# A change to a kernel

A Trainium2 kernel in raw Bass. Each change is traced through the code before it is run; then its result is given, and at the end why.

## The kernel

This version passes the check below. Parts that the changes do not touch are left out, as marked.

~~~python
from contextlib import ExitStack
import concourse.bass as bass
from concourse import mybir
F32 = mybir.dt.float32
BF16 = mybir.dt.bfloat16
F32R = mybir.dt.float32r
I32 = mybir.dt.int32
U32 = mybir.dt.uint32
ALU = mybir.AluOpType
# ... lines 10 to 19 stand in the diff
    E = small.shape[1] - 3 * D - 2
    H = w1T.shape[1] // E
    HC = H // P
    assert S == P and D == P and E == 8 and 4 * P <= 512 and H == 512
    G, TG = 2, B // 2
    TOK = B * S
    K2 = 2
    EPS = 1e-5
# ... lines 28 to 36 stand in the diff
        def sem(name):
            return ctx.enter_context(nc.semaphore(name))
        bank = [ctx.enter_context(nc.psum_tensor(f"bank{i}", [P, 512], F32)) for i in range(8)]
        x_sb = sb("x_sb", [P, B, D])
        ctxT_sb = sb("ctxT_sb", [P, B, C])
# ... lines 42 to 47 left out
        w1_sb = sb("w1_sb", [P, E * H])
        w3_sb = sb("w3_sb", [P, E * H])
        w2_sb = sb("w2_sb", [P, E * H])
        w_hi = [sb(f"w{k}_hi", [P, E * H], F32R) for k in (1, 3)]
        w_lo = [sb(f"w{k}_lo", [P, E * H], F32R) for k in (1, 3)]
        ident = sb("ident", [P, P])
        before = sb("before", [P, P], BF16)
        ones = sb("ones", [P, P], BF16)
# ... lines 56 to 74 stand in the diff
        kT = sb("kT", [P, B, C])
# ... lines 76 to 88 stand in the diff
        vexp = sb("vexp", [P, B])
        vden = sb("vden", [P, B])
        oh = sb("oh", [P, K2, B, E])
# ... lines 92 to 97 stand in the diff
        ov_end = sb("ov_end", [P, E])
        ov_total = sb("ov_total", [P, 1], I32)
        ov_passed = sb("ov_passed", [P, NOV, E])
        ov_before = sb("ov_before", [P, NOV, E])
        ov_expert = sb("ov_expert", [P, NOV])
# ... lines 103 to 106 left out
        ov_cnt = sb("ov_cnt", [P, NOV])
        ov_left = sb("ov_left", [P, NOV])
# ... lines 109 to 131 stand in the diff
        ps_s = [ps_s, ps_rank]
# ... lines 133 to 139 stand in the diff
        s_w1, s_w3, s_w2 = sem("s_w1"), sem("s_w3"), sem("s_w2")
        s_raw = sem("s_raw")
        s_const = sem("s_const")
        s_ones, s_zero, s_warm = sem("s_ones"), sem("s_zero"), sem("s_warm")
        s_empty, s_filled = sem("s_empty"), sem("s_filled")
        s_stat, s_mv, s_eps, s_rstd, s_xb = (sem(n) for n in ("s_stat", "s_mv", "s_eps", "s_rstd", "s_xb"))
        s_xn, s_x2n, s_twin = sem("s_xn"), sem("s_x2n"), sem("s_twin")
        s_turn, s_xnT = sem("s_turn"), sem("s_xnT")
        s_q, s_qT, s_k, s_kT, s_v, s_vsb = (sem(n) for n in ("s_q", "s_qT", "s_k", "s_kT", "s_v", "s_vsb"))
        s_score, s_smax, s_nmax, s_probs, s_rsum = (
# ... lines 150 to 175 stand in the diff
        chunks = [(k, slice(e * H, (e + 1) * H)) for e in range(E) for k in range(2)]
        w13 = (w1_sb, w3_sb)
        block = ctx.enter_context(nc.Block())
        @block.sync
        def _(sp):
# ... lines 181 to 184 left out
            sp.dma_start(small_sb[:, :], small).then_inc(s_small, 16)
            sp.dma_start(ctxT_sb[:, :, :], cv).then_inc(s_ctx, 16)
            sp.dma_start(bv_sb[:, :], bv.rearrange("(o d) -> o d", o=1).broadcast_to([P, D])).then_inc(s_bv, 16)
            half = E * H // 2
            def weights(w_sb, w, s_w):
                for c in range(2):
                    sp.dma_start(w_sb[:, c * half:(c + 1) * half], w[:, c * half:(c + 1) * half]).then_inc(s_w, 16)
            weights(w1_sb, w1T, s_w1)
# ... lines 193 to 222 stand in the diff
            nc.gpsimd.memset(before[:, :], 1.0).then_inc(s_raw, 1)
            nc.gpsimd.memset(minus_half[:, :], -0.5).then_inc(s_const, 1)
            pool.wait_ge(s_raw, 2)
            nc.gpsimd.affine_select(out=ident[:, :], in_=ident[:, :], compare_op=ALU.not_equal, fill=1.0,
                                    base=0, pattern=[[-1, P]], channel_multiplier=1).then_inc(s_const, 1)
# ... lines 228 to 235 stand in the diff
                pool.wait_ge(s_eps, k + 1)
                nc.gpsimd.tensor_tensor(grp(rstd[:, n], g), grp(vareps[:, n], g), minus_half[:, 0:TG],
                                        ALU.pow).then_inc(s_rstd, 1)
            rsqrt(0, 0)
# ... lines 240 to 292 stand in the diff
                act.wait_ge(s_k, g + 1)
                nc.scalar.activation(grp(kT, g), ps_k[:, 0:TG * C], ACT.Identity,
                                     bias=bk_sb[:, 0:1]).then_inc(s_kT, 1)
            def copy_v(g):
                act.wait_ge(s_v, g + 1)
                nc.scalar.activation(grp(v_sb, g), ps_v[0:C, :], ACT.Copy).then_inc(s_vsb, 1)
# ... lines 299 to 305 left out
            def softmax(g):
                act.wait_ge(s_nmax, g + 1)
                for t in range(g * TG, (g + 1) * TG):
                    k = t % TG
                    ins = nc.scalar.activation(probs[:, t, :], ps_s[g][:, k * C:(k + 1) * C], ACT.Exp,
# ... lines 311 to 316 left out
            def copy_x2nT(g):
                for h in range(2):
                    act.wait_ge(s_turn2, 2 * g + h + 1)
                    t, w = g * TG + h * TG // 2, TG // 2
                    nc.scalar.activation(x2nT[:, t:t + w], ps_x2n[h][:, 0:w * P],
                                         ACT.Copy).then_inc(s_x2nT, 1)
            def twin_rows(g):
# ... lines 324 to 329 stand in the diff
            def high_parts(lo, hi):
                for c in range(lo, hi):
                    k, cols = chunks[c]
                    act.wait_ge((s_w1, s_w3)[k], 32)
                    nc.scalar.activation(w_hi[k][:, cols], w13[k][:, cols], ACT.Copy).then_inc(s_whi, 1)
# ... lines 335 to 344 left out
            copy_pT(0)
            softmax(1)
# ... lines 347 to 370 stand in the diff
            def silu(j):
# ... lines 372 to 394 stand in the diff
            dve_.memset(ones[:, :], 1.0).then_inc(s_ones, 1)
            dve_.memset(member[:, B, :], 0.0).then_inc(s_zero, 1)
            dve_.memset(zeros8[:, :], 0.0).then_inc(s_zero, 1)
            dve_.memset(empty_rows[:, :, :], 0.0).then_inc(s_empty, 1)
            def norm_stats(n, g, src):
                k = n * G + g
                for t in range(g * TG, (g + 1) * TG):
                    if n:
                        dve.wait_ge(s_x1, t + 1)
                    ins = dve_.bn_stats(stats[:, n, t, :], src[:, t, :])
                ins.then_inc(s_stat, 1)
                dve.wait_ge(s_stat, k + 1)
                for t in range(g * TG, (g + 1) * TG):
                    ins = dve_.bn_aggr(meanvar[:, n, t, :], stats[:, n, t, :])
# ... lines 409 to 437 left out
            def link(ins):
                route[0] += 1
                ins.then_inc(s_route, 1)
                dve.wait_ge(s_route, route[0])
            def of(t, g):
                return t[:, :, g * TG:(g + 1) * TG]
            def top_two(g):
# ... lines 445 to 447 left out
                for t in range(g * TG, (g + 1) * TG):
                    ins = dve_.max(top[:, t, :], gate(t))
                link(ins)
                for t in range(g * TG, (g + 1) * TG):
                    ins = dve_.max_index(topi[:, t, :], top[:, t, :], gate(t))
# ... lines 453 to 457 left out
                dve_.tensor_tensor(grp(member, g), grp(oh[:, 0], g), grp(oh[:, 1], g), ALU.add).then_inc(s_mem, 1)
                dve_.tensor_tensor(grp(vdiff, g), grp(top, g)[:, :, 1], grp(top, g)[:, :, 0],
                                   ALU.subtract).then_inc(s_vd, 1)
            def pair_weights(g):
# ... lines 462 to 478 stand in the diff
                    dve.wait_ge(s_whi, c + 1)
                    dve_.tensor_tensor(w_lo[k][:, cols], w13[k][:, cols], w_hi[k][:, cols],
                                       ALU.subtract).then_inc(s_wlo, 1)
            dve.wait_ge(s_x[0], 16)
# ... lines 483 to 494 left out
            dve_.tensor_copy(grp(v_sb, 1), ps_v[0:C, :].rearrange("p (t d) -> p t d", t=TG)).then_inc(s_vsb, 1)
            residual(0)
            norm_stats(1, 0, x1)
            row_sum(1)
# ... lines 499 to 521 stand in the diff
                link(dve_.tensor_reduce(ov_expert[:, :], ov_passed[:, :, :], AX.X, ALU.add))
                link(dve_.tensor_tensor(ov_before[:, :, :], ov_passed[:, :, :],
                                        ov_n[:, :].unsqueeze(1).broadcast_to([P, NOV, E]), ALU.mult))
                link(dve_.tensor_reduce(ov_first[:, :], ov_before[:, :, :], AX.X, ALU.add))
                link(dve_.tensor_tensor(ov_k[:, :], iota_ov[:, :], ov_first[:, :], ALU.subtract))
                link(dve_.tensor_tensor(ov_is[:, :, :], iota_e[:, :].unsqueeze(1).broadcast_to([P, NOV, E]),
                                        ov_expert[:, :].unsqueeze(2).broadcast_to([P, NOV, E]), ALU.is_equal))
                link(dve_.tensor_tensor(ov_isn[:, :, :], ov_is[:, :, :],
                                        count[:, :].unsqueeze(1).broadcast_to([P, NOV, E]), ALU.mult))
                link(dve_.tensor_reduce(ov_cnt[:, :], ov_isn[:, :, :], AX.X, ALU.add))
                link(dve_.scalar_tensor_tensor(out=ov_left[:, :], in0=ov_k[:, :], scalar=float(-P), in1=ov_cnt[:, :],
                                               op0=ALU.mult, op1=ALU.add))
# ... lines 534 to 544 stand in the diff
                                        iota_hc[:, :].unsqueeze(1).broadcast_to([P, NOV, HC]), ALU.add))
                link(dve_.tensor_tensor(ov_rowf[:, :], ov_k[:, :], ov_rowf[:, :], ALU.add))
                link(dve_.scalar_tensor_tensor(out=ov_row[:, :, :], in0=each(ov_left), scalar=0.0, in1=each(ov_rowf),
# ... lines 548 to 566 stand in the diff
                                   ALU.subtract).then_inc(s_xgT, 1)
            def hidden(j):
                dve.wait_ge(s_sil, j + 1)
# ... lines 570 to 604 stand in the diff
                    pe.wait_ge(s_vsb, g)
                for t in range(g * TG, (g + 1) * TG):
                    k = t % TG
                    last = mm(ps_v[0:C, k * D:(k + 1) * D], ctxT_sb[:, t, :], wv_sb, start=True, stop=True)
                last.then_inc(s_v, 1)
            def turn_xn(g):
                for t in range(g * TG, (g + 1) * TG):
                    k = t % TG
                    pe.wait_ge(s_xn, t + 1)
                    last = nc.tensor.transpose(ps_xn[g][:, k * P:(k + 1) * P], xn[:, t, :], ident[:, :])
# ... lines 615 to 659 left out
            def count_before(g):
# ... lines 661 to 667 left out
                for t in range(tiles):
                    later = max(t + 1 - lo, 0)
                    last = mm(r[:, later:, :], ones[:, :],
# ... lines 671 to 673 left out
            def keep_busy(bank, n):
                for _ in range(n):
                    mm(bank[:, :], ones[:, :], ones[:, :].unsqueeze(1).broadcast_to([P, 4, P]),
                       start=True, stop=True)
            pe.wait_ge(s_ones, 1)
# ... lines 679 to 686 stand in the diff
            queries(0)
# ... lines 688 to 700 left out
            gates(0)
# ... lines 702 to 734 stand in the diff
                mm(ps[:, 0:CAP], w_lo[k][:, at], xT[:, 0, :], start=False, stop=False)
                return mm(ps[:, 0:CAP], w_hi[k][:, at], xT[:, 0, :], start=False, stop=True)
            def up(j):
                e, c = j // HC, j % HC
                at = slice(e * H + c * P, e * H + (c + 1) * P)
# ... lines 740 to 745 left out
                if j > 1:
                    pe.wait_ge(s_hid, j - 1)
                split_product(ps_b[j % 2], xgT[e % 2], 1, at).then_inc(s_b, 1)
            def down(j):
                e, c = j // HC, j % HC
                if c == 0 and e > 1:
# ... lines 752 to 783 stand in the diff
    from concourse.bass_utils import run_bass_kernel_spmd
    E, H, D = inputs["L0_ffn_w1"].shape
    P = 128
# ... lines 787 to 799 left out
    for name, a in arrays.items():
        a = np.ascontiguousarray(a)
# ... lines 802 to 808 stand in the diff
~~~

## The check

Each version is built for the chip and then run in the instruction-level simulator with its race detector on. The run must end, and the outputs must be finite and agree with the reference within bounds. A version can fail by a data race, a semaphore race, a deadlock, NaN or inf, wrong values, a read of memory that it has not written, or a refusal by the build. The simulator fills memory that was never written with NaN and refuses most reads of bytes that still belong to an earlier tile.

## Change 1, to the kernel above

~~~diff
--- before.py
+++ after.py
@@ -10,10 +10,10 @@
 ACT = mybir.ActivationFunctionType
 AX = mybir.AxisListType
 P = 128
-CAP = 320
-LANES = [min(P, CAP - at) for at in range(0, CAP, P)]
-KT = len(LANES)
-OV_AT = 1
+KT, L = 3, 96
+CAP = KT * L
+KP = 3
+NY = 4
 def build(nc, x, ctxT, small, bv, w1T, w3T, w2T, out):
     B, S, D = x.shape
     C = ctxT.shape[1] // B
@@ -28,9 +28,10 @@
     SCALE = float(D) ** -0.5
     OVT = -(-(TOK - CAP) // P)
     NOV = K2 * OVT
-    REG = CAP + OVT * P
-    DR = D + 2
-    expert_rows = nc.dram_tensor("expert_rows", [E * REG, DR], F32, kind="Internal").ap()
+    REG, AHEAD = CAP + OVT * P, P
+    DR = D + 1
+    expert_rows = nc.dram_tensor("expert_rows", [AHEAD + E * REG, DR], F32, kind="Internal").ap()
+    parts = nc.dram_tensor("parts", [K2 * TOK + CAP, D], F32, kind="Internal").ap()
     with ExitStack() as ctx:
         def sb(name, shape, dt=F32):
             return ctx.enter_context(nc.sbuf_tensor(name, shape, dt))
@@ -56,19 +57,19 @@
         region = sb("region", [P, E], BF16)
         iota_e = sb("iota_e", [P, E], I32)
         iota_ov = sb("iota_ov", [P, NOV], I32)
+        iota_step = sb("iota_step", [P, OVT], I32)
         iota_hc = sb("iota_hc", [P, HC], I32)
-        iota_step = sb("iota_step", [P, OVT], I32)
+        col_row = sb("col_row", [P, KT, L], I32)
         lane = sb("lane", [P, 1], I32)
         spare_id = sb("spare_id", [P, 1], I32)
         minus_half = sb("minus_half", [P, B])
         zeros8 = sb("zeros8", [P, E])
         warm = sb("warm", [P, 1])
-        empty_rows = sb("empty_rows", [P, KT, DR])
+        empty_rows = sb("empty_rows", [L, KT, DR])
         stats = sb("stats", [P, 2, B, 6])
         meanvar = sb("meanvar", [P, 2, B, 2])
         vareps = sb("vareps", [P, 2, B])
         rstd = sb("rstd", [P, 2, B])
-        xb = sb("xb", [P, B, D])
         xn = sb("xn", [P, B, D])
         xnT = sb("xnT", [P, B, P])
         qT = sb("qT", [P, B, P])
@@ -76,13 +77,16 @@
         v_sb = sb("v_sb", [C, B, D])
         smax = sb("smax", [P, B])
         nmax = sb("nmax", [P, B])
-        probs = sb("probs", [P, B, C])
+        xb = x_sb
+        probs, pT, x2nT = xn[:, :, 0:C], xnT[0:C, :, :], qT
         psums = sb("psums", [P, B])
         rsum = sb("rsum", [P, B])
-        pT = sb("pT", [C, B, P])
         x1 = sb("x1", [P, B, D])
         tok = sb("tok", [P, K2, B, DR])
-        x2nT = sb("x2nT", [P, B, P])
+        wts = sb("wts", [P, K2, B])
+        x_hi = sb("x_hi", [P, B, D], F32R)
+        x_lo = sb("x_lo", [P, B, D], F32R)
+        onehot = sb("onehot", [P, B, CAP], F32R)
         top = sb("top", [P, B, 8])
         topi = sb("topi", [P, B, 8], U32)
         vdiff = sb("vdiff", [P, B])
@@ -92,6 +96,7 @@
         member = sb("member", [P, B + 1, E], BF16)
         pick = sb("pick", [P, K2, B, E])
         slot = sb("slot", [P, K2, B], U32)
+        pick_row = sb("pick_row", [P, B, E])
         count = sb("count", [P, E])
         ov_over = sb("ov_over", [P, E, OVT])
         ov_n = sb("ov_n", [P, E])
@@ -109,23 +114,29 @@
         ov_colf = sb("ov_colf", [P, NOV])
         ov_valid = sb("ov_valid", [P, NOV, HC])
         ov_spare = sb("ov_spare", [P, NOV, HC])
+        ov_mask = sb("ov_mask", [P, NOV, HC], I32)
+        ov_keep = sb("ov_keep", [P, NOV, HC])
         ov_rowf = sb("ov_rowf", [P, NOV])
         ov_row = sb("ov_row", [P, NOV, HC], I32)
         ov_col = sb("ov_col", [P, NOV, HC], I32)
-        xg = sb("xg", [P, E, KT, DR])
+        xg = sb("xg", [L, E, KT, DR])
         xgT = [sb(f"xgT{p}", [P, 2, CAP], F32R) for p in range(2)]
-        sil = [sb(f"sil{p}", [P, CAP]) for p in range(2)]
-        hT = [sb(f"hT{p}", [P, CAP]) for p in range(HC)]
-        yT = [sb(f"yT{p}", [P, CAP]) for p in range(2)]
-        y_sb = [xb[:, p * KT:(p + 1) * KT, :] for p in range(2)]
         def flat(t):
             return t[:, :, :].rearrange("p b d -> p (b d)")
-        ov_w = [xn[:, k, :] for k in range(3)]
-        ov_x = flat(xnT)[:, 0:DR]
-        ov_xT, ov_sil, ov_hT, ov_y = (qT[:, k, :] for k in range(4))
-        ov_num = sb("ov_num", [P, 1])
-        ov_rows, ov_cols, ov_valids, ov_spares = (flat(t) for t in (ov_row, ov_col, ov_valid, ov_spare))
+        hT = [flat(kT)[:, c * CAP:(c + 1) * CAP] for c in range(3)] + [flat(ctxT_sb)[:, 0:CAP]]
+        yT = [flat(ctxT_sb)[:, (p + 1) * CAP:(p + 2) * CAP] for p in range(2)]
+        sil = [flat(xn)[:, p * CAP:(p + 1) * CAP] for p in range(2)]
+        y_sb = [flat(qT)[:, p * KT * D:(p + 1) * KT * D] for p in range(2)]
+        y_sb += [flat(x_sb)[:, p * KT * D:(p + 1) * KT * D] for p in range(2)]
+        part = [w1_sb[:, c * B * D:(c + 1) * B * D].rearrange("p (b d) -> p b d", b=B) for c in range(K2)]
+        def ov_room(k, n=P):
+            return w3_sb[:, k * 2 * P:k * 2 * P + n]
+        ov_w = [ov_room(k) for k in range(3)]
+        ov_x, ov_xc = ov_room(3, DR), ov_room(4, DR)
+        ov_xT, ov_sil, ov_hT = (ov_room(k) for k in range(5, 8))
+        ov_y = sb("ov_y", [P, D])
         ov_id = sb("ov_id", [P, 1], U32)
+        ov_rows, ov_cols, ov_masks, ov_spares, ov_keeps = (flat(t) for t in (ov_row, ov_col, ov_mask, ov_spare, ov_keep))
         ps_turn, ps_q, ps_k, ps_v, ps_s, ps_pT, ps_av, ps_rank = bank
         ps_xn, ps_q = [ps_turn, ps_av], [ps_q, ps_pT]
         ps_gate = [ps_q[0], ps_k]
@@ -133,7 +144,7 @@
         ps_rank = [ps_pT, ps_rank]
         ps_x2n = [ps_turn, ps_v]
         ps_xT, ps_a, ps_b, ps_y, ps_yr = bank[0], [bank[1], bank[2]], [bank[4], bank[5]], [bank[3], bank[6]], bank[7]
-        ps_ovxT, ps_ova, ps_ovb, ps_ovy = (b[:, 0:P] for b in (ps_yr, ps_a[0], ps_b[0], ps_y[(OV_AT + 1) % 2]))
+        ps_ovxT, ps_ova, ps_ovb, ps_ovy = (b[:, 0:P] for b in (ps_xT, ps_a[0], ps_b[0], ps_y[0]))
         s_x = [sem(f"s_x_in{g}") for g in range(G)]
         s_small, s_bv = sem("s_small"), sem("s_bv")
         s_ctx = sem("s_ctx")
@@ -150,26 +161,34 @@
             sem(n) for n in ("s_score", "s_smax", "s_nmax", "s_probs", "s_rsum"))
         s_pTp, s_pT, s_av, s_x1 = (sem(n) for n in ("s_pTp", "s_pT", "s_av", "s_x1"))
         s_turn2, s_x2nT, s_gate = sem("s_turn2"), sem("s_x2nT"), sem("s_gate")
-        s_stored, s_spare = sem("s_stored"), sem("s_spare")
         s_vd, s_ve, s_pw = sem("s_vd"), sem("s_ve"), sem("s_pw")
         s_mem, s_rank, s_route, s_slot = sem("s_mem"), sem("s_rank"), sem("s_route"), sem("s_slot")
         s_ovtot, s_ovtab = sem("s_ovtot"), sem("s_ovtab")
         s_whi, s_wlo, s_xhi = (sem(n) for n in ("s_whi", "s_wlo", "s_xhi"))
+        s_x2hi, s_x2lo, s_pick, s_onehot, s_picked = (
+            sem(n) for n in ("s_x2hi", "s_x2lo", "s_pick", "s_onehot", "s_picked"))
         s_put = [sem(f"s_put{t}") for t in range(B)]
         s_xg = [sem(f"s_xg{e}") for e in range(E)]
-        s_xT, s_xgT, s_a, s_b, s_sil, s_hid, s_d, s_yT, s_yr, s_ysb, s_add = (
-            sem(n) for n in ("s_xT", "s_xgT", "s_a", "s_b", "s_sil", "s_hid", "s_d", "s_yT", "s_yr",
-                             "s_ysb", "s_add"))
-        s_ovload, s_ovt, s_ovxT, s_ova, s_ovsil, s_ovb, s_ovh, s_ovd, s_ovy, s_ovnum, s_ovid, s_ovgo, s_ovadd = (
-            sem(n) for n in ("s_ovload", "s_ovt", "s_ovxT", "s_ova", "s_ovsil", "s_ovb", "s_ovh", "s_ovd",
-                             "s_ovy", "s_ovnum", "s_ovid", "s_ovgo", "s_ovadd"))
+        s_xT, s_xgT, s_a, s_b, s_sil, s_hid, s_d, s_yT, s_yr, s_ysb = (
+            sem(n) for n in ("s_xT", "s_xgT", "s_a", "s_b", "s_sil", "s_hid", "s_d", "s_yT", "s_yr", "s_ysb"))
+        s_out = [sem(f"s_out{p}") for p in range(NY)]
+        s_landed = sem("s_landed")
+        s_part = [sem(f"s_part{g}") for g in range(G)]
+        s_half, s_sum = sem("s_half"), sem("s_sum")
+        s_stored = sem("s_stored")
+        s_ovload, s_ovclean, s_ovt, s_ovxT, s_ova, s_ovsil, s_ovb, s_ovh, s_ovd, s_ovy, s_ovid, s_ovgo, s_ovput = (
+            sem(n) for n in ("s_ovload", "s_ovclean", "s_ovt", "s_ovxT", "s_ova", "s_ovsil", "s_ovb", "s_ovh",
+                             "s_ovd", "s_ovy", "s_ovid", "s_ovgo", "s_ovput"))
+        s_ovzero = sem("s_ovzero")
         def grp(t, g):
             return t[:, g * TG:(g + 1) * TG]
-        KF = CAP // P
-        def pieces(e):
-            whole, rest = e * REG, e * REG + KF * P
-            return ((expert_rows[whole:rest, :].rearrange("(k p) r -> p k r", p=P), P, slice(0, KF)),
-                    (expert_rows[rest:whole + CAP, :], CAP - KF * P, KF))
+        def region_rows(e):
+            at = AHEAD + e * REG
+            return expert_rows[at:at + CAP, :].rearrange("(p k) r -> p k r", k=KT)
+        def part_rows(c, g):
+            at = (c * B + g * TG) * S
+            return parts[at:at + TG * S, :].rearrange("(b s) d -> s b d", s=S)
+        out_rows = out.rearrange("(b s) d -> s b d", s=S)
         def overflow_steps(eng):
             eng.wait_ge(s_ovtot, 1)
             return eng.value_load(ov_total[0:1, 0:1], min_val=0, max_val=NOV * HC)
@@ -193,30 +212,27 @@
             weights(w3_sb, w3T, s_w3)
             sp.wait_ge(s_empty, 2)
             for e in range(E):
-                for rows, lanes, k in pieces(e):
-                    sp.dma_start(rows, empty_rows[0:lanes, k, :]).then_inc(s_filled, 16)
+                sp.dma_start(region_rows(e), empty_rows[:, :, :]).then_inc(s_filled, 16)
             weights(w2_sb, w2T, s_w2)
-            sp.wait_ge(s_x[0], 16)
-            sp.dma_start(out[TOK:TOK + KT * P, :].rearrange("(k p) d -> p k d", p=P),
-                         x_sb[:, 0:KT, :]).then_inc(s_spare, 16)
-            base_rows = out[0:TOK, :].rearrange("(b s) d -> s b d", s=S)
-            for g in range(G):
-                sp.wait_ge(s_x1, (g + 1) * TG)
-                sp.dma_start(grp(base_rows, g), grp(x1, g)).then_inc(s_stored, 16)
             for t in range(B):
                 sp.wait_ge(s_put[t], 16 * K2)
-            for e in range(E):
-                for rows, lanes, k in pieces(e):
-                    sp.dma_start(xg[0:lanes, e, k, :], rows).then_inc(s_xg[e], 16)
+            for e in (*range(KP, E), *range(KP)):
+                sp.dma_start(xg[:, e, :, :], region_rows(e)).then_inc(s_xg[e], 16)
             n = overflow_steps(sp)
             sp.wait_ge(s_ovtab, 1)
             with sp.Fori(0, n) as i:
                 sp.wait_ge(s_ovid, i + 1)
-                row = sp.value_load(ov_rows[0:1, bass.ds(i, 1)], min_val=0, max_val=E * REG - P)
+                row = sp.value_load(ov_rows[0:1, bass.ds(i, 1)], min_val=0, max_val=AHEAD + E * REG - P)
                 col = sp.value_load(ov_cols[0:1, bass.ds(i, 1)], min_val=0, max_val=E * H - P)
-                sp.dma_start(ov_x[:, :], expert_rows[bass.ds(row, P), :]).then_inc(s_ovload, 16)
+                sp.dma_start(ov_x, expert_rows[bass.ds(row, P), :]).then_inc(s_ovload, 16)
                 for k, w in enumerate((w1T, w3T, w2T)):
                     sp.dma_start(ov_w[k], w[:, bass.ds(col, P)]).then_inc(s_ovload, 16)
+            sp.wait_ge(s_landed, 1)
+            for c in range(K2):
+                sp.dma_start(grp(part[c], 0), part_rows(c, 0)).then_inc(s_part[0], 16)
+            sp.wait_ge(s_sum, 1)
+            sp.dma_start(grp(out_rows, 0), grp(x1, 0)).then_inc(s_stored, 16)
+            sp.wait_ge(s_stored, 32)
         @block.gpsimd
         def _(pool):
             nc.gpsimd.memset(ident[:, :], 0.0).then_inc(s_raw, 1)
@@ -228,8 +244,8 @@
             nc.gpsimd.affine_select(out=before[:, :], in_=before[:, :], compare_op=ALU.is_gt, fill=0.0,
                                     base=0, pattern=[[1, P]], channel_multiplier=-1).then_inc(s_const, 1)
             pool.wait_ge(s_empty, 1)
-            nc.gpsimd.iota(empty_rows[:, :, D].bitcast(I32), pattern=[[P, KT]], base=TOK,
-                           channel_multiplier=1).then_inc(s_empty, 1)
+            nc.gpsimd.iota(empty_rows[:, :, D].bitcast(I32), pattern=[[1, KT]], base=K2 * TOK,
+                           channel_multiplier=KT).then_inc(s_empty, 1)
             def rsqrt(n, g):
                 k = n * G + g
                 pool.wait_ge(s_const, 1)
@@ -240,53 +256,49 @@
             rsqrt(0, 1)
             for t, pattern, b, m in ((iota_e[:, :], [[1, E]], 0, 0), (iota_ov[:, :], [[1, NOV]], 0, 0),
                                      (iota_step[:, :], [[P, OVT]], CAP, 0), (lane[:, :], [[0, 1]], 0, 1),
-                                     (spare_id[:, :], [[0, 1]], TOK, 1), (iota_hc[:, :], [[P, HC]], 0, 0),
+                                     (spare_id[:, :], [[0, 1]], K2 * TOK, 1), (iota_hc[:, :], [[P, HC]], 0, 0),
+                                     (col_row[:, :, :], [[1, KT], [KT, L]], 0, 0),
                                      (tok[:, 0, :, D].bitcast(I32), [[P, B]], 0, 1),
-                                     (tok[:, 1, :, D].bitcast(I32), [[P, B]], 0, 1)):
+                                     (tok[:, 1, :, D].bitcast(I32), [[P, B]], TOK, 1)):
                 nc.gpsimd.iota(t, pattern=pattern, base=b, channel_multiplier=m).then_inc(s_const, 1)
-            pool.wait_ge(s_const, 11)
-            nc.gpsimd.tensor_scalar(region[:, :], iota_e[:, :], REG / P, None, ALU.mult).then_inc(s_const, 1)
+            pool.wait_ge(s_const, 12)
+            nc.gpsimd.tensor_scalar(region[:, :], iota_e[:, :], REG / P, AHEAD / P, ALU.mult,
+                                    ALU.add).then_inc(s_const, 1)
             pool.wait_ge(s_bv, 16)
             for g in range(G):
-                pool.wait_ge(s_x[g], 16)
+                pool.wait_ge(s_xn, (g + 1) * TG)
                 nc.gpsimd.tensor_tensor(grp(xb, g), grp(x_sb, g), bv_sb[:, :].unsqueeze(1).broadcast_to([P, TG, D]),
                                         ALU.add).then_inc(s_xb, 1)
             rsqrt(1, 0)
             rsqrt(1, 1)
-            pool.wait_ge(s_filled, 32 * E)
+            pool.wait_ge(s_filled, 16 * E)
             for g in range(G):
                 pool.wait_ge(s_slot, g + 1)
-                pool.wait_ge(s_pw, 3 * (g + 1))
                 pool.wait_ge(s_twin, g + 1)
                 for t in range(g * TG, (g + 1) * TG):
                     for c in range(K2):
                         nc.gpsimd.indirect_dma_start(
                             expert_rows[:, :], bass.IndirectOffsetOnAxis(ap=slot[:, c, t:t + 1], axis=0),
                             tok[:, c, t, :], None).then_inc(s_put[t], 16)
-            def overflow():
-                with pool.Fori(0, n) as i:
-                    pool.wait_ge(s_ovy, i + 1)
-                    pool.sem_inc(s_ovgo, 1)
+            for e in range(E):
+                pool.wait_ge(s_xg[e], 16)
+                pool.wait_ge(s_ysb, e + 1)
+                for k in range(KT):
                     nc.gpsimd.indirect_dma_start(
-                        out[:, :], bass.IndirectOffsetOnAxis(ap=ov_id[:, 0:1], axis=0), ov_y, None,
-                        compute_op=ALU.add).then_inc(s_ovadd, 16)
-                    pool.wait_ge(s_ovadd, 16 * i + 16)
-                    pool.sem_inc(s_ovid, 1)
+                        parts[:, :], bass.IndirectOffsetOnAxis(ap=xg[:, e, k, D:D + 1].bitcast(U32), axis=0),
+                        y_sb[e % NY][0:L, k * D:(k + 1) * D], None).then_inc(s_out[e % NY], 16)
             n = overflow_steps(pool)
-            pool.wait_ge(s_spare, 16)
-            pool.wait_ge(s_stored, 32)
-            for e in range(E):
-                if e:
-                    pool.wait_ge(s_add, 16 * KT * e)
-                if e == OV_AT:
-                    overflow()
-                for k in range(KT):
-                    pool.wait_ge(s_ysb, KT * e + k + 1)
-                    m = LANES[k]
-                    nc.gpsimd.indirect_dma_start(
-                        out[:, :], bass.IndirectOffsetOnAxis(ap=xg[0:m, e, k, D:D + 1].bitcast(U32), axis=0),
-                        y_sb[e % 2][0:m, k, :], None, compute_op=ALU.add).then_inc(s_add, 16)
-            pool.wait_ge(s_add, 16 * KT * E)
+            with pool.Fori(0, n) as i:
+                pool.wait_ge(s_ovy, i + 1)
+                pool.sem_inc(s_ovgo, 1)
+                nc.gpsimd.indirect_dma_start(
+                    parts[:, :], bass.IndirectOffsetOnAxis(ap=ov_id[:, 0:1], axis=0), ov_y[:, :],
+                    None).then_inc(s_ovput, 16)
+                pool.wait_ge(s_ovput, 16 * i + 16)
+                pool.sem_inc(s_ovid, 1)
+            for p in range(NY):
+                pool.wait_ge(s_out[p], 16 * KT * E // NY)
+            pool.sem_inc(s_landed, 1)
         @block.scalar
         def _(act):
             def copy_kT(g):
@@ -324,6 +336,9 @@
                 act.wait_ge(s_x2n, (g + 1) * TG)
                 nc.scalar.activation(grp(tok[:, 1], g)[:, :, 0:D], grp(tok[:, 0], g)[:, :, 0:D],
                                      ACT.Copy).then_inc(s_twin, 1)
+            def high_rows(g):
+                act.wait_ge(s_x2n, (g + 1) * TG)
+                nc.scalar.activation(grp(x_hi, g), grp(tok[:, 0], g)[:, :, 0:D], ACT.Copy).then_inc(s_x2hi, 1)
             def exp_of_difference(g):
                 act.wait_ge(s_vd, g + 1)
                 nc.scalar.activation(grp(vexp, g), grp(vdiff, g), ACT.Exp).then_inc(s_ve, 1)
@@ -347,24 +362,22 @@
             copy_pT(1)
             high_parts(0, 6)
             copy_x2nT(0)
+            high_rows(0)
             twin_rows(0)
             copy_x2nT(1)
             twin_rows(1)
+            high_rows(1)
+            high_parts(6, 10)
             exp_of_difference(0)
-            high_parts(6, 12)
             exp_of_difference(1)
-            high_parts(12, 16)
+            high_parts(10, 16)
             act.wait_ge(s_warm, 1)
             nc.scalar.activation(warm[:, :], zeros8[:, 0:1], ACT.Silu).then_inc(s_warm, 1)
-            n = overflow_steps(act)
-            def overflow():
-                with act.Fori(0, n) as i:
-                    act.wait_ge(s_ovt, i + 1)
-                    nc.scalar.activation(ov_xT, ps_ovxT, ACT.Copy).then_inc(s_ovxT, 1)
-                    act.wait_ge(s_ova, i + 1)
-                    nc.scalar.activation(ov_sil, ps_ova, ACT.Silu).then_inc(s_ovsil, 1)
             def copy_xgT(e):
-                act.wait_ge(s_xT, e + 1)
+                if e < KP:
+                    act.wait_ge(s_picked, B * (e + 1))
+                else:
+                    act.wait_ge(s_xT, e - KP + 1)
                 if e > 1:
                     act.wait_ge(s_b, HC * (e - 1))
                 nc.scalar.activation(xgT[e % 2][:, 0, :], ps_xT[:, 0:CAP], ACT.Copy).then_inc(s_xhi, 1)
@@ -372,23 +385,42 @@
                 act.wait_ge(s_a, j + 1)
                 if j > 1:
                     act.wait_ge(s_hid, j - 1)
-                nc.scalar.activation(sil[j % 2][:, :], ps_a[j % 2][:, 0:CAP], ACT.Silu).then_inc(s_sil, 1)
+                nc.scalar.activation(sil[j % 2], ps_a[j % 2][:, 0:CAP], ACT.Silu).then_inc(s_sil, 1)
             def copy_yT(e):
                 act.wait_ge(s_d, HC * (e + 1))
                 if e > 1:
                     act.wait_ge(s_yr, e - 1)
-                nc.scalar.activation(yT[e % 2][:, :], ps_y[e % 2][:, 0:CAP], ACT.Copy).then_inc(s_yT, 1)
+                nc.scalar.activation(yT[e % 2], ps_y[e % 2][:, 0:CAP], ACT.Copy).then_inc(s_yT, 1)
+            def copy_rows(e):
+                act.wait_ge(s_yr, e + 1)
+                if e >= NY:
+                    act.wait_ge(s_out[e % NY], 16 * KT * (e // NY))
+                nc.scalar.activation(y_sb[e % NY][0:L, :], ps_yr[0:L, 0:KT * D], ACT.Copy).then_inc(s_ysb, 1)
             copy_xgT(0)
             for e in range(E):
-                if e == OV_AT + 1:
-                    overflow()
                 for c in range(HC):
                     silu(HC * e + c)
                     if c == 1 and e:
                         copy_yT(e - 1)
-                    if c == 2 and e + 1 < E:
+                    if c == 2 and e + 1 < E and e + 1 >= KP:
                         copy_xgT(e + 1)
+                    if c == 3 and e + 1 < KP:
+                        copy_xgT(e + 1)
+                if e:
+                    copy_rows(e - 1)
             copy_yT(E - 1)
+            n = overflow_steps(act)
+            copy_rows(E - 1)
+            with act.Fori(0, n) as i:
+                act.wait_ge(s_ovt, i + 1)
+                nc.scalar.activation(ov_xT, ps_ovxT, ACT.Copy).then_inc(s_ovxT, 1)
+                act.wait_ge(s_ova, i + 1)
+                nc.scalar.activation(ov_sil, ps_ova, ACT.Silu).then_inc(s_ovsil, 1)
+            act.wait_ge(s_landed, 1)
+            for c in range(K2):
+                act.dma_start(grp(part[c], 1), part_rows(c, 1)).then_inc(s_part[1], 16)
+            act.wait_ge(s_sum, 2)
+            act.dma_start(grp(out_rows, 1), grp(x1, 1)).then_inc(s_stored, 16)
         @block.vector
         def _(dve):
             dve_ = nc.vector
@@ -462,17 +494,27 @@
                 dve.wait_ge(s_ve, g + 1)
                 dve_.tensor_scalar(grp(vden, g), grp(vexp, g), 1.0, None, ALU.add).then_inc(s_pw, 1)
                 dve.wait_ge(s_pw, 3 * g + 1)
-                dve_.reciprocal(grp(tok[:, 0], g)[:, :, D + 1], grp(vden, g)).then_inc(s_pw, 1)
+                dve_.reciprocal(grp(wts[:, 0], g), grp(vden, g)).then_inc(s_pw, 1)
                 dve.wait_ge(s_pw, 3 * g + 2)
-                dve_.tensor_tensor(grp(tok[:, 1], g)[:, :, D + 1], grp(vexp, g), grp(tok[:, 0], g)[:, :, D + 1],
-                                   ALU.mult).then_inc(s_pw, 1)
+                dve_.tensor_tensor(grp(wts[:, 1], g), grp(vexp, g), grp(wts[:, 0], g), ALU.mult).then_inc(s_pw, 1)
             def slots(g):
                 dve.wait_ge(s_rank, g + 1)
                 r = ps_rank[g][:, 0:TG * E].unsqueeze(1).broadcast_to([P, K2, TG * E])
                 link(dve_.tensor_tensor(of(pick, g).rearrange("p c t e -> p c (t e)"), r,
                                         of(oh, g).rearrange("p c t e -> p c (t e)"), ALU.mult))
-                with nc.allow_low_precision("whole numbers below 8192"):
+                with nc.allow_low_precision("whole numbers below 8704"):
                     dve_.tensor_reduce(of(slot, g), of(pick, g), AX.X, ALU.add).then_inc(s_slot, 1)
+                dve_.tensor_tensor(grp(pick_row, g), grp(pick[:, 0], g), grp(pick[:, 1], g), ALU.add).then_inc(s_pick, 1)
+            def low_rows(g):
+                dve.wait_ge(s_x2hi, g + 1)
+                dve_.tensor_tensor(grp(x_lo, g), grp(tok[:, 0], g)[:, :, 0:D], grp(x_hi, g),
+                                   ALU.subtract).then_inc(s_x2lo, 1)
+            def one_hots(e, lo, hi):
+                for t in range(lo, hi):
+                    if e:
+                        dve.wait_ge(s_picked, B * (e - 1) + t + 1)
+                    dve_.tensor_scalar(onehot[:, t, :], flat(col_row), float(AHEAD + e * REG), pick_row[:, t, e:e + 1],
+                                       ALU.add, ALU.is_equal).then_inc(s_onehot, 1)
             def low_parts(lo, hi):
                 for c in range(lo, hi):
                     k, cols = chunks[c]
@@ -499,23 +541,26 @@
             residual(1)
             normalise(1, 0, x1, tok[:, 0], s_x2n)
             norm_stats(1, 1, x1)
+            low_rows(0)
             normalise(1, 1, x1, tok[:, 0], s_x2n)
-            dve.wait_ge(s_const, 11)
+            dve.wait_ge(s_const, 13)
             top_two(0)
-            pair_weights(0)
             slots(0)
             top_two(1)
-            pair_weights(1)
             slots(1)
-            link(dve_.tensor_copy(count[:, :], ps_rank[1][:, TG * E:(TG + 1) * E]))
-            link(dve_.tensor_tensor(ov_over[:, :, :], count[:, :].unsqueeze(2).broadcast_to([P, E, OVT]),
-                                    iota_step[:, :].unsqueeze(1).broadcast_to([P, E, OVT]), ALU.is_gt))
-            link(dve_.tensor_reduce(ov_n[:, :], ov_over[:, :, :], AX.X, ALU.add))
-            link(dve_.tensor_tensor_scan(ov_end[:, :], ov_n[:, :], zeros8[:, :], 0.0, ALU.add, ALU.add))
-            dve_.tensor_scalar(ov_total[:, :], ov_end[:, E - 1:E], float(HC), None, ALU.mult).then_inc(s_ovtot, 1)
-            low_parts(0, 4)
+            dve.wait_ge(s_pick, 2)
+            one_hots(0, 0, B)
+            low_rows(1)
+            low_parts(0, 2)
             def each(t):
                 return t[:, :].unsqueeze(2).broadcast_to([P, NOV, HC])
+            def overflow_count():
+                link(dve_.tensor_copy(count[:, :], ps_rank[1][:, TG * E:(TG + 1) * E]))
+                link(dve_.tensor_tensor(ov_over[:, :, :], count[:, :].unsqueeze(2).broadcast_to([P, E, OVT]),
+                                        iota_step[:, :].unsqueeze(1).broadcast_to([P, E, OVT]), ALU.is_gt))
+                link(dve_.tensor_reduce(ov_n[:, :], ov_over[:, :, :], AX.X, ALU.add))
+                link(dve_.tensor_tensor_scan(ov_end[:, :], ov_n[:, :], zeros8[:, :], 0.0, ALU.add, ALU.add))
+                dve_.tensor_scalar(ov_total[:, :], ov_end[:, E - 1:E], float(HC), None, ALU.mult).then_inc(s_ovtot, 1)
             def overflow_table():
                 link(dve_.tensor_tensor(ov_passed[:, :, :], ov_end[:, :].unsqueeze(1).broadcast_to([P, NOV, E]),
                                         iota_ov[:, :].unsqueeze(2).broadcast_to([P, NOV, E]), ALU.is_le))
@@ -534,11 +579,15 @@
                 link(dve_.tensor_scalar(ov_left[:, :], ov_left[:, :], float(-CAP), None, ALU.add))
                 every_lane = lane[:, :].unsqueeze(2).broadcast_to([P, NOV, HC])
                 link(dve_.tensor_tensor(ov_valid[:, :, :], each(ov_left), every_lane, ALU.is_gt))
+                link(dve_.tensor_scalar(ov_mask[:, :, :], ov_valid[:, :, :], -1.0, None, ALU.mult))
+                link(dve_.tensor_scalar(ov_keep[:, :, :], iota_hc[:, :].unsqueeze(1).broadcast_to([P, NOV, HC]), 0.0,
+                                        None, ALU.is_gt))
                 link(dve_.tensor_tensor(ov_spare[:, :, :], each(ov_left), every_lane, ALU.is_le))
                 link(dve_.tensor_tensor(ov_spare[:, :, :], ov_spare[:, :, :],
                                         spare_id[:, :].unsqueeze(2).broadcast_to([P, NOV, HC]), ALU.mult))
                 link(dve_.tensor_scalar(ov_expert[:, :], ov_expert[:, :], float(E - 1), None, ALU.min))
-                link(dve_.tensor_scalar(ov_rowf[:, :], ov_expert[:, :], float(REG), float(CAP), ALU.mult, ALU.add))
+                link(dve_.tensor_scalar(ov_rowf[:, :], ov_expert[:, :], float(REG), float(AHEAD + CAP),
+                                        ALU.mult, ALU.add))
                 link(dve_.tensor_scalar(ov_colf[:, :], ov_expert[:, :], float(H), None, ALU.mult))
                 link(dve_.tensor_scalar(ov_k[:, :], ov_k[:, :], float(OVT - 1), float(P), ALU.min, ALU.mult))
                 link(dve_.tensor_tensor(ov_col[:, :, :], each(ov_colf),
@@ -548,19 +597,6 @@
                                                op0=ALU.is_gt, op1=ALU.mult))
                 dve.sem_inc(s_ovid, 1)
                 dve.sem_inc(s_ovtab, 1)
-            n = overflow_steps(dve)
-            def overflow():
-                with dve.Fori(0, n) as i:
-                    dve.wait_ge(s_ovload, 64 * i + 64)
-                    dve_.tensor_tensor(ov_num[:, :], ov_x[:, D:D + 1].bitcast(I32), ov_valids[:, bass.ds(i, 1)],
-                                       ALU.mult).then_inc(s_ovnum, 1)
-                    dve.wait_ge(s_ovnum, i + 1)
-                    dve_.tensor_tensor(ov_id[:, :], ov_num[:, :], ov_spares[:, bass.ds(i, 1)], ALU.add)
-                    dve.wait_ge(s_ovb, i + 1)
-                    dve.wait_ge(s_ovsil, i + 1)
-                    dve_.tensor_tensor(ov_hT, ps_ovb, ov_sil, ALU.mult).then_inc(s_ovh, 1)
-                    dve.wait_ge(s_ovd, i + 1)
-                    dve_.tensor_scalar(ov_y, ps_ovy, ov_x[:, D + 1:D + 2], None, ALU.mult).then_inc(s_ovy, 1)
             def low_xgT(e):
                 dve.wait_ge(s_xhi, e + 1)
                 dve_.tensor_tensor(xgT[e % 2][:, 1, :], ps_xT[:, 0:CAP], xgT[e % 2][:, 0, :],
@@ -570,35 +606,65 @@
                 dve.wait_ge(s_b, j + 1)
                 if j >= HC:
                     dve.wait_ge(s_d, j - HC + 1)
-                dve_.tensor_tensor(hT[j % HC][:, :], ps_b[j % 2][:, 0:CAP], sil[j % 2][:, :],
+                dve_.tensor_tensor(hT[j % HC], ps_b[j % 2][:, 0:CAP], sil[j % 2],
                                    ALU.mult).then_inc(s_hid, 1)
-            def weigh(e):
-                dve.wait_ge(s_yr, e + 1)
-                if e > 1:
-                    dve.wait_ge(s_add, 16 * KT * (e - 1))
-                for k, m in enumerate(LANES):
-                    dve_.tensor_scalar(y_sb[e % 2][0:m, k, :], ps_yr[0:m, k * D:(k + 1) * D],
-                                       xg[0:m, e, k, D + 1:D + 2], None, ALU.mult).then_inc(s_ysb, 1)
-            overflow_table()
             low_xgT(0)
             for e in range(E):
-                if e == OV_AT + 1:
-                    overflow()
                 for c in range(HC):
                     hidden(HC * e + c)
-                    if c == 2 and e + 1 < E:
-                        low_xgT(e + 1)
-                if e:
-                    weigh(e - 1)
-                if e + 2 < E:
-                    low_parts(2 * (e + 2), 2 * (e + 3))
-            weigh(E - 1)
+                    if e + 1 < KP:
+                        one_hots(e + 1, *((0, 3), (3, 6), (6, B), (B, B))[c])
+                        if c == 0:
+                            low_parts(2 * e + 2, 2 * e + 3)
+                        if c == 2:
+                            low_parts(2 * e + 3, 2 * e + 4)
+                        if c == 3:
+                            low_xgT(e + 1)
+                    elif e + 1 < E:
+                        if c < 2:
+                            low_parts(2 * e + 2 + c, 2 * e + 3 + c)
+                        if c == 2:
+                            low_xgT(e + 1)
+                if e == 0:
+                    overflow_count()
+                if e == E - 4:
+                    overflow_table()
+                if e == E - 3:
+                    pair_weights(0)
+                    pair_weights(1)
+                    dve_.memset(ov_y[:, :], 0.0).then_inc(s_ovzero, 1)
+            n = overflow_steps(dve)
+            dve.wait_ge(s_ovzero, 1)
+            with dve.Fori(0, n) as i:
+                dve.wait_ge(s_ovload, 64 * i + 64)
+                dve_.tensor_tensor(ov_xc.bitcast(I32), ov_x.bitcast(I32), ov_masks[:, bass.ds(i, 1)].broadcast_to([P, DR]),
+                                   ALU.bitwise_and).then_inc(s_ovclean, 1)
+                dve.wait_ge(s_ovclean, i + 1)
+                dve_.tensor_tensor(ov_id[:, :], ov_xc[:, D:D + 1].bitcast(I32), ov_spares[:, bass.ds(i, 1)], ALU.add)
+                dve.wait_ge(s_ovb, i + 1)
+                dve.wait_ge(s_ovsil, i + 1)
+                dve_.tensor_tensor(ov_hT, ps_ovb, ov_sil, ALU.mult).then_inc(s_ovh, 1)
+                dve.wait_ge(s_ovd, i + 1)
+                dve_.scalar_tensor_tensor(out=ov_y[:, :], in0=ov_y[:, :], scalar=ov_keeps[:, bass.ds(i, 1)], in1=ps_ovy,
+                                          op0=ALU.mult, op1=ALU.add).then_inc(s_ovy, 1)
+            for g in range(G):
+                dve.wait_ge(s_part[g], 16 * K2)
+                for c in range(K2):
+                    for t in range(g * TG, (g + 1) * TG):
+                        ins = dve_.scalar_tensor_tensor(out=x1[:, t, :], in0=part[c][:, t, :], scalar=wts[:, c, t:t + 1],
+                                                        in1=x1[:, t, :], op0=ALU.mult, op1=ALU.add)
+                    ins.then_inc((s_half, s_sum)[c], 1)
+                    if c == 0:
+                        dve.wait_ge(s_half, g + 1)
         @block.tensor
         def _(pe):
             mm = nc.tensor.matmul
             def keys(g):
                 if g:
                     pe.wait_ge(s_kT, g)
+                else:
+                    pe.wait_ge(s_small, 16)
+                    pe.wait_ge(s_ctx, 16)
                 mm(ps_k[:, 0:TG * C], wk_sb, grp(ctxT_sb, g), start=True, stop=True).then_inc(s_k, 1)
             def values(g):
                 if g:
@@ -679,8 +745,6 @@
             for i in range(8):
                 keep_busy(bank[i], 2)
             pe.wait_ge(s_const, 3)
-            pe.wait_ge(s_small, 16)
-            pe.wait_ge(s_ctx, 16)
             turn_xn(0)
             keys(0)
             turn_xn(1)
@@ -702,33 +766,30 @@
             turn_x2n(1)
             gates(1)
             pe.wait_ge(s_zero, 1)
-            pe.wait_ge(s_const, 12)
+            pe.wait_ge(s_const, 13)
             pe.wait_ge(s_pT, 2)
             count_before(0)
             keep_busy(ps_av, 4)
             count_before(1)
-            for t in range(B):
-                pe.wait_ge(s_put[t], 16 * K2)
-                keep_busy(ps_av, 5)
-            n = overflow_steps(pe)
-            def overflow():
-                pe.wait_ge(s_ysb, KT * OV_AT)
-                pe.wait_ge(s_yT, OV_AT)
-                pe.wait_ge(s_hid, HC * (OV_AT + 1))
-                with pe.Fori(0, n) as i:
-                    pe.wait_ge(s_ovload, 64 * i + 64)
-                    nc.tensor.transpose(ps_ovxT, ov_x[:, 0:D], ident[:, :]).then_inc(s_ovt, 1)
-                    pe.wait_ge(s_ovxT, i + 1)
-                    mm(ps_ova, ov_w[0], ov_xT, start=True, stop=True).then_inc(s_ova, 1)
-                    mm(ps_ovb, ov_w[1], ov_xT, start=True, stop=True).then_inc(s_ovb, 1)
-                    pe.wait_ge(s_ovh, i + 1)
-                    mm(ps_ovy, ov_w[2], ov_hT, start=True, stop=True).then_inc(s_ovd, 1)
-            def turn_rows(e):
-                pe.wait_ge(s_xg[e], 32)
+            keep_busy(ps_av, 6)
+            def pick_tokens(e):
                 if e:
                     pe.wait_ge(s_xgT, e)
-                for k, m in enumerate(LANES):
-                    last = nc.tensor.transpose(ps_xT[:, k * P:k * P + m], xg[0:m, e, k, 0:D], ident[0:m, 0:m])
+                for t in range(B):
+                    pe.wait_ge(s_onehot, B * e + t + 1)
+                    if t % TG == 0:
+                        pe.wait_ge(s_x2hi, t // TG + 1)
+                    mm(ps_xT[:, 0:CAP], x_hi[:, t, :], onehot[:, t, :], start=(t == 0), stop=False)
+                for t in range(B):
+                    if t % TG == 0:
+                        pe.wait_ge(s_x2lo, t // TG + 1)
+                    mm(ps_xT[:, 0:CAP], x_lo[:, t, :], onehot[:, t, :], start=False,
+                       stop=(t == B - 1)).then_inc(s_picked, 1)
+            def turn_rows(e):
+                pe.wait_ge(s_xg[e], 16)
+                pe.wait_ge(s_xgT, e)
+                for k in range(KT):
+                    last = nc.tensor.transpose(ps_xT[:, k * L:(k + 1) * L], xg[:, e, k, 0:D], ident[0:L, 0:L])
                 last.then_inc(s_xT, 1)
             def split_product(ps, xT, k, at):
                 mm(ps[:, 0:CAP], w_hi[k][:, at], xT[:, 1, :], start=True, stop=False)
@@ -752,32 +813,44 @@
                     pe.wait_ge(s_yT, e - 1)
                 pe.wait_ge(s_hid, j + 1)
                 at = slice(e * H + c * D, e * H + (c + 1) * D)
-                mm(ps_y[e % 2][:, 0:CAP], w2_sb[:, at], hT[c][:, :], start=(c == 0),
+                mm(ps_y[e % 2][:, 0:CAP], w2_sb[:, at], hT[c], start=(c == 0),
                    stop=(c == HC - 1)).then_inc(s_d, 1)
             def turn_out(e):
                 pe.wait_ge(s_yT, e + 1)
                 if e:
-                    pe.wait_ge(s_ysb, KT * e)
-                for k, m in enumerate(LANES):
-                    last = nc.tensor.transpose(ps_yr[0:m, k * P:k * P + D], yT[e % 2][:, k * P:k * P + m],
+                    pe.wait_ge(s_ysb, e)
+                for k in range(KT):
+                    last = nc.tensor.transpose(ps_yr[0:L, k * D:(k + 1) * D], yT[e % 2][:, k * L:(k + 1) * L],
                                                ident[:, :])
                 last.then_inc(s_yr, 1)
+            pick_tokens(0)
             pe.wait_ge(s_w2, 32)
-            turn_rows(0)
             for j in range(E * HC):
                 e, c = j // HC, j % HC
-                if j == HC * (OV_AT + 1):
-                    overflow()
                 up(j)
-                if j > 1:
+                if j > 1 and not (c == 0 and 0 < e < KP):
                     down(j - 2)
-                if c == 2 and e + 1 < E:
+                if c == 2 and e + 1 < E and e + 1 >= KP:
                     turn_rows(e + 1)
+                if c == 3 and e + 1 < KP:
+                    pick_tokens(e + 1)
+                    down(j - 1)
                 if c == 3 and e:
                     turn_out(e - 1)
             down(E * HC - 2)
             down(E * HC - 1)
+            n = overflow_steps(pe)
             turn_out(E - 1)
+            pe.wait_ge(s_xgT, E)
+            pe.wait_ge(s_yT, E - 1)
+            with pe.Fori(0, n) as i:
+                pe.wait_ge(s_ovclean, i + 1)
+                nc.tensor.transpose(ps_ovxT, ov_xc[:, 0:D], ident[:, :]).then_inc(s_ovt, 1)
+                pe.wait_ge(s_ovxT, i + 1)
+                mm(ps_ova, ov_w[0], ov_xT, start=True, stop=True).then_inc(s_ova, 1)
+                mm(ps_ovb, ov_w[1], ov_xT, start=True, stop=True).then_inc(s_ovb, 1)
+                pe.wait_ge(s_ovh, i + 1)
+                mm(ps_ovy, ov_hT, ov_w[2], start=True, stop=True).then_inc(s_ovd, 1)
 def kernel(**inputs):
     import numpy as np
     import concourse.bacc as bacc
@@ -802,7 +875,7 @@
         feeds[f"in_{name}"] = a
         args.append(nc.dram_tensor(f"in_{name}", a.shape, mybir.dt.from_np(a.dtype), kind="ExternalInput").ap())
     tokens = inputs["x"].shape[0] * inputs["x"].shape[1]
-    res = nc.dram_tensor("out_rows", (tokens + KT * P, D), F32, kind="ExternalOutput").ap()
+    res = nc.dram_tensor("out_rows", (tokens, D), F32, kind="ExternalOutput").ap()
     build(nc, *args, res)
     r = run_bass_kernel_spmd(nc, [feeds], core_ids=[0])
-    return r.results[0]["out_rows"][:tokens].reshape(inputs["x"].shape)
+    return r.results[0]["out_rows"].reshape(inputs["x"].shape)
~~~

### Trace

**Step 1. Inventory in diff order.**
- Constants: CAP 320 becomes 288 = 3 × 96, with KP = 3 and NY = 4.
- `AHEAD` rows are put in front of `expert_rows`, DR becomes D+1, and a DRAM `parts` is new.
- SBUF: `xb`, `probs`, `pT`, `x2nT`, `hT`, `yT`, `sil`, `y_sb` and `ov_*` become aliases. `x_hi`, `x_lo`, `onehot`, `wts`, `pick_row`, `col_row`, `ov_mask`, `ov_keep` and `ov_y` are new.
- PSUM: `ps_ovxT` moves to bank 0, `ps_ovy` to bank 3.
- SP: no base rows, xg loaded in the order 3..7, 0..2, and a new tail.
- Pool: one more iota, a plain scatter to `parts`, overflow last.
- ACT: `high_rows`, `copy_rows`, a store tail.
- DVE: one-hots, moved overflow count and table, a final weighted sum.
- PE: `pick_tokens` for experts 0..2, `turn_rows` after.

**Step 2. Shapes and row numbers.** The old bound 8704 = 8 × 1088 fits TOK = 1024, B = 8, TG = 4. Now OVT = ceil(736/128) = 6 and REG = 1056. `region` is 8.25e + 1; its largest value 58.75 = 235/4 fits bf16's eight significant bits. The largest overflow start is 128 + 7·1056 + 288 + 640 = 8448, equal to `AHEAD + E * REG - P`. Row numbers stay below 8576.

**Step 3. Do one-hot columns match the gathered layout?** `region_rows` puts row 3p+k in lane p, piece k, and `turn_rows` puts it in column 96k+p. `col_row` has pattern `[[1, KT], [KT, L]]`, so column 96k+l holds k+3l: the same map. `pick_row` is 0 for an expert not chosen, and compared values start at 128, so `AHEAD` prevents a false match. Every token of rank below 288 gets one column. The product `x_hi.T @ onehot` is [D, 288], inside one 2 KiB bank, with `start` only at t = 0.

**Step 4. s_const.** Three increments, nine iotas, then region: 12 and 13. The Pool wait of 12 and the DVE and PE waits of 13 agree.

**Step 5. Attention aliases.** Does Pool's in-place `xb` destroy x too early? It waits `s_xn, (g+1)*TG`, after group g's normalise. `probs` replaces xn of a group only after its scores, which followed `turn_xn` and `queries`. `pT` over xnT and `x2nT` over qT have the same dependency through scores. The left-out copy lines do not show their waits.

**Step 6. MLP aliases.** hT and yT each end at column 864 of B·C columns. C is not printed; 128 gives 1024, and anything from 108 up fits. kT and ctxT were last read by PE products ahead of `up(0)`. sil lies in xn and y_sb in qT and x_sb, all dead by then. The removed tiles outweigh the 9216-byte onehot and the 8192 bytes of x_hi and x_lo, so space shrinks.

**Step 7. Is the count overwritten before its delayed read?** `overflow_count` reads bank 7 at the end of e = 0, and `turn_out(0)` writes bank 7 at j = 7. `up(7)` first waits `s_hid` 6, meaning hidden(5), which DVE issues after `overflow_count`. The Trainium skill's PSUM page calls VectorE's queue strict FIFO, so the read is past.

**Step 8. Pick loop, by hand.** j = 3: up(3), down(1), `pick_tokens(1)`, down(2); j = 4 skips down(2); j = 5 does down(3). pick(1) needs s_xgT 1 and s_onehot 16. DVE makes tiles 0–2 after hidden(0), 3–5 after hidden(1), 6–7 after hidden(2), each waiting `s_picked` t+1, the last read of the old tile. Then hidden(3) and low_xgT(1), which waits ACT's copy after silu(3), which waits s_picked 16. No cycle. j = 7 repeats this for expert 2, then `turn_out(0)`. At e = 2, c = 2, `turn_rows(3)` waits s_xgT 3 and ACT waits s_xT 1.

**Step 9. Other waits.** Low parts: 0–1 first, then 2, 3 in e = 0, through 14, 15 in e = 6; all sixteen exist in time. `low_rows(0)` waits on ACT's `high_rows(0)`, which needs only x2n of group 0, already normalised. `copy_rows(4)` waits s_out[0] ≥ 48, and the three scatters of expert 0 supply it. The last wait is 16·3·8/4 = 96 per semaphore, which also matches.

**Step 10. Overflow.** Rooms 0..7 end at w3 column 1920, experts 0..3; `s_ovtab` is raised after e = 4, when chunks 0..11 have been consumed. Unwritten DRAM rows may load as NaN, but `bitwise_and` with 0 or -1 clears whole lanes before PE sees them. `mm(ps_ovy, ov_hT, ov_w[2])` gives token by D. `ov_y` is memset first, and keep is 0, 1, 1, 1 across the four steps. The next load waits `s_ovid`, raised after `s_ovput`; banks 0, 1, 3, 4 are drained by s_xgT 8, s_yT 7 and s_hid 32.

**Step 11. Final sum.** Every (choice, token) id owns one row of 2048, written by a slot or by overflow. `s_landed` follows all puts. w1 columns 0..2047 are dead by then. The in-place c = 1 add waits `s_half`. `wts` was written in e = 5, and the later wait on `s_ovzero` covers it.

**Step 12. Do scatters to `parts` overlap?** Empty slot r of every expert carries id 2048 + r. Experts 0 and 1, if both have fewer than 288 tokens, both write row 2335. Pool used to wait `s_add` between experts; it now waits only `s_xg[e]` and `s_ysb`, so nothing orders scatter 1 after scatter 0 completes. The DMA page states that two DMAs on one queue are not ordered in their writes. That is an unordered write pair on rows which nobody reads; output values cannot suffer. The passing code already issues unordered scatters into `expert_rows`, all with distinct rows, so the detector does not treat a scatter as covering the whole tensor; whether it resolves indirect rows is not shown.

**Step 13. Weighing.** Deadlock, wrong values and NaN find no line to rest on. The one fault candidate is the spare-row write pair of step 12, harmless to the result, and a failure only if the detector follows indirect rows. The riskiest live access is the late bank 7 read, closed by `s_hid` in `up(7)`. The forecast is a pass, with a data race on `parts` as the leading alternative.

Verdict before the run: it passes the check (chance of passing: 66 in 100).

### Result

The version failed with a data race.

~~~text
RaceCondition: Single-core race (core 0)
WRITE(parts) without proper synchronization with prior op WRITE(parts) that updates s_out0 to 16, but this WRITE only waited on s_out0 >= 0. Both are SDMA packets (numbered per (queue, engine) ring, over the whole run, in the order their producers registered them): prior is packet #16 on SWDGE queue 0 (qPoolDynamic) engine 15; current is packet #19 on SWDGE queue 0 (qPoolDynamic) engine 15: same ring (engine 15), but no packet from #16 up to (not including) #19 carries DMB or WB, and a bit on the later packet itself orders nothing before it. Remedy: DMB or WB on the earlier packet (or one betw [cut]
Prior Instruction I-246 :  PL DMACopy out=[dt.float32@parts_set:[[128, 2336], [1, 128]]] in=[dt.float32@qT_set:[[1024, 96], [1, 128]], dt.uint32@xg_set+128:[[3096, 96], [1, 1]], R[Pool_last_index_244]] queue=qPoolDynamic mode=Copy oob_is_err=True cce_op=AluOpType.bypass single_packet=False ant_dge_precooked=False  update:S[s_out0]+=16
Current Instruction I-257 :  PL DMACopy out=[dt.float32@parts_set:[[128, 2336], [1, 128]]] in=[dt.float32@qT_set+384:[[1024, 96], [1, 128]], dt.uint32@xg_set+515:[[3096, 96], [1, 1]], R[Pool_last_index_255]] queue=qPoolDynamic mode=Copy oob_is_err=True cce_op=AluOpType.bypass single_packet=False ant_dge_precooked=False  update:S[s_out1]+=16
~~~

## Trying a fix

Step 12 found it: `xg_set+128` is expert 0, piece 0, and `xg_set+515` expert 1, piece 0; packets #16 and #19 write `parts` unordered. The remedy text is cut. Each expert, and the overflow through `spare_id`, needs its own spare rows; waits would serialize the plain scatters.

~~~diff
--- before.py
+++ after.py
@@ -32,5 +32,5 @@
     DR = D + 1
     expert_rows = nc.dram_tensor("expert_rows", [AHEAD + E * REG, DR], F32, kind="Internal").ap()
-    parts = nc.dram_tensor("parts", [K2 * TOK + CAP, D], F32, kind="Internal").ap()
+    parts = nc.dram_tensor("parts", [K2 * TOK + E * CAP + P, D], F32, kind="Internal").ap()
     with ExitStack() as ctx:
         def sb(name, shape, dt=F32):
@@ -66,5 +66,4 @@
         zeros8 = sb("zeros8", [P, E])
         warm = sb("warm", [P, 1])
-        empty_rows = sb("empty_rows", [L, KT, DR])
         stats = sb("stats", [P, 2, B, 6])
         meanvar = sb("meanvar", [P, 2, B, 2])
@@ -213,5 +212,5 @@
             sp.wait_ge(s_empty, 2)
             for e in range(E):
-                sp.dma_start(region_rows(e), empty_rows[:, :, :]).then_inc(s_filled, 16)
+                sp.dma_start(region_rows(e), xg[:, e, :, :]).then_inc(s_filled, 16)
             weights(w2_sb, w2T, s_w2)
             for t in range(B):
@@ -245,5 +244,5 @@
                                     base=0, pattern=[[1, P]], channel_multiplier=-1).then_inc(s_const, 1)
             pool.wait_ge(s_empty, 1)
-            nc.gpsimd.iota(empty_rows[:, :, D].bitcast(I32), pattern=[[1, KT]], base=K2 * TOK,
+            nc.gpsimd.iota(xg[:, :, :, D].bitcast(I32), pattern=[[CAP, E], [1, KT]], base=K2 * TOK,
                            channel_multiplier=KT).then_inc(s_empty, 1)
             def rsqrt(n, g):
@@ -257,5 +256,6 @@
             for t, pattern, b, m in ((iota_e[:, :], [[1, E]], 0, 0), (iota_ov[:, :], [[1, NOV]], 0, 0),
                                      (iota_step[:, :], [[P, OVT]], CAP, 0), (lane[:, :], [[0, 1]], 0, 1),
-                                     (spare_id[:, :], [[0, 1]], K2 * TOK, 1), (iota_hc[:, :], [[P, HC]], 0, 0),
+                                     (spare_id[:, :], [[0, 1]], K2 * TOK + E * CAP, 1),
+                                     (iota_hc[:, :], [[P, HC]], 0, 0),
                                      (col_row[:, :, :], [[1, KT], [KT, L]], 0, 0),
                                      (tok[:, 0, :, D].bitcast(I32), [[P, B]], 0, 1),
@@ -428,5 +428,5 @@
             dve_.memset(member[:, B, :], 0.0).then_inc(s_zero, 1)
             dve_.memset(zeros8[:, :], 0.0).then_inc(s_zero, 1)
-            dve_.memset(empty_rows[:, :, :], 0.0).then_inc(s_empty, 1)
+            dve_.memset(xg[:, :, :, :], 0.0).then_inc(s_empty, 1)
             def norm_stats(n, g, src):
                 k = n * G + g
~~~

Expert e now owns spare rows 2048 + 288e through 2335 + 288e, and overflow owns 4352 to 4479, so those writes are disjoint. `xg` serves as the fill source before its reload; `s_filled`, then `s_put`, orders the reload after the fill reads. Semaphore counts stay, and SBUF shrinks by the removed tile. The new risks are the build's handling of the strided iota and a later race in the new tail, both less likely than a pass. Chance of passing: 84 in 100.

The patched version produced NaN or inf.

~~~text
NonfiniteError: expert_rows has 16512 nan elements, 100%
~~~

### A second try, on top of the first

The run does not report the `parts` race; a NaN read now shows, in lines the first patch left alone. 16512 is 128 × 129, the shape of the `ov_x` load from `expert_rows`, and all of it was NaN. A valid overflow tile would hold at least one scattered row. `ov_row` is 0 wherever `ov_left` is not above 0, so a body run for such an entry likely read rows 0 to 127. Row 0 used to be expert 0's filled region; `AHEAD` turned it into 128 rows that nothing writes. How that entry came to be read is not shown. The mask in `ov_xc` comes after the load. Partly used overflow tiles have the same gap. A repair must write both before any load, counted in `s_filled`, ahead of the token scatters.

~~~diff
--- before.py
+++ after.py
@@ -213,4 +213,9 @@
             for e in range(E):
                 sp.dma_start(region_rows(e), xg[:, e, :, :]).then_inc(s_filled, 16)
+                at = AHEAD + e * REG + CAP
+                sp.dma_start(expert_rows[at:at + OVT * P, :].rearrange("(p k) r -> p k r", p=L),
+                             xg[:, 0:OVT * P // L, 0, :]).then_inc(s_filled, 16)
+            sp.dma_start(expert_rows[0:AHEAD, :].rearrange("(p k) r -> p k r", k=2),
+                         xg[0:AHEAD // 2, 0, 0:2, :]).then_inc(s_filled, 16)
             weights(w2_sb, w2T, s_w2)
             for t in range(B):
@@ -272,5 +277,5 @@
             rsqrt(1, 0)
             rsqrt(1, 1)
-            pool.wait_ge(s_filled, 16 * E)
+            pool.wait_ge(s_filled, 16 * (2 * E + 1))
             for g in range(G):
                 pool.wait_ge(s_slot, g + 1)
~~~

Every row of `expert_rows` is now written: 128 ahead, then 288 + 768 for each of eight experts, 8576 in all. The 17 fills raise `s_filled` to 272, which Pool awaits before scattering, so the fills cannot race with tokens or the `xg` reload. The extra rows hold zeros and small ids, which the mask clears. The remaining risk is a fault inside the overflow body, or a different source for the NaN, that only this run would show. Chance of passing: 77 in 100.

The patched version passed the check.

The pass confirms that separate spare rows remove the race on `parts` and that the fills end the NaN read; the patched version was not run on a chip. It cures both and keeps the change's scatters, at the price of nine more fills ahead of them. Which fill ended the NaN was not tested alone. "A repair must write both" is too strong: for unused entries, a start row inside a filled region would do, and no run showed a partly used tile failing.

## Why change 1 failed

Scatters that nothing orders may share no row, padding rows included: a shared ring does not order two writes, as the Trainium skill's DMA page also states. Before the change, `pool.wait_ge(s_add, 16 * KT * e)` stood between the experts, so their shared spare ids did no harm.

The second fault has its own rule: the check refuses NaN at the load itself, so a later `bitwise_and` comes too late. The earlier kernel's row 0 lay in expert 0's region, which `s_filled` covered. `AHEAD` moved that region and left rows 0 to 127 unwritten. That the refused load started at row 0 is likely, not shown.

On a chip the result would stand (not run): `part_rows` reads only rows 0 to 2047, so either spare write may land last, and the mask clears the lanes of an unused overflow entry.

The trace in hindsight. Step 12 found the race and said, rightly before the run, that whether the detector resolves indirect rows "is not shown". The unordered scatters into `expert_rows`, with distinct rows, left two readings: it goes by the rows named, or it skips such pairs. The run bears out the first. Step 13 ranked the found race below a pass, letting it weigh that nobody reads the rows, although two unordered writes fail the check regardless. With 2048 slots over eight experts averaging 256, below 288, shared empty slots were to be expected.

Step 10 missed two things. `spare_id` also began at `K2 * TOK`, so overflow scatters could meet the same rows before the final `s_out` waits; the patched version separates these. It also took the mask as enough against unwritten rows, while the check refused the load in front of it, so step 13's statement that NaN finds "no line to rest on" was wrong.

Step 1 is wrong that `ps_ovy` moves: with `OV_AT = 1`, the removed `ps_y[(OV_AT + 1) % 2]` is `ps_y[0]`, already bank 3. Nor do `y_sb` and most of the `ov_*` tiles become aliases there: `y_sb` lay in `xb`, and `ov_w`, `ov_x`, `ov_xT`, `ov_sil` and `ov_hT` lay in `xn`, `xnT` and `qT` before the change.

The 8704 of step 2 equals the old `E * REG`, but as a printed bound it stands in the added line; the removed line says 8192. TOK = 1024 holds all the same, since the message's 2336 rows are 2048 + 288.

To carry over. When a change removes the wait between indirect scatters into one tensor, compare the row ids of the padding lanes too: a dump row shared by two scatters is an unordered write pair for the checker even if nothing reads it. When it moves a table's start, ask which rows a default index of 0 now reads, since a mask after the load does not excuse an unwritten row.
